# A change to a kernel

A Trainium2 kernel in raw Bass. Each change is traced through the code before it is run; then its result is given, and at the end why.

## The inputs

The reference program's inputs, by name, type and shape:

~~~text
L0_attn_hidden_states: float32 [4, 512, 128]
L0_attn_Wq: float32 [128, 128]
L0_attn_bq: float32 [128]
L0_attn_Wqa: float32 [128, 16]
L0_attn_bqa: float32 [16]
L0_attn_Wk: float32 [128, 128]
L0_attn_bk: float32 [128]
L0_attn_Wka: float32 [128, 16]
L0_attn_bka: float32 [16]
L0_attn_Wt: float32 [128, 128]
L0_attn_bt: float32 [128]
L0_ffn_w_gate: float32 [352, 128]
L0_ffn_w_up: float32 [352, 128]
L0_ffn_w_down: float32 [128, 352]
L0_c: float32 [4, 128]
L0_wmod: float32 [128, 768]
L1_attn_W_in: float32 [2, 512, 128]
L1_attn_conv_w: float32 [2, 256, 4]
L1_attn_conv_b: float32 [2, 256]
L1_attn_W_x: float32 [2, 40, 256]
L1_attn_W_dt: float32 [2, 256, 8]
L1_attn_b_dt: float32 [2, 256]
L1_attn_A_log: float32 [2, 256, 16]
L1_attn_D: float32 [2, 256]
L1_attn_W_out: float32 [2, 128, 256]
L1_ffn_router_w: float32 [8, 128]
L1_ffn_w1: float32 [8, 128, 512]
L1_ffn_b1: float32 [8, 512]
L1_ffn_w2: float32 [8, 512, 128]
L1_ffn_b2: float32 [8, 128]
L1_c: float32 [4, 128]
L1_wmod: float32 [128, 768]
~~~

## The kernel

This version passes the check below. Parts that the changes do not touch are left out, as marked.

~~~python
from contextlib import ExitStack
import numpy as np
import concourse.bass as bass
from concourse import mybir
ALU = mybir.AluOpType
ACT = mybir.ActivationFunctionType
AX = mybir.AxisListType.X
F32 = mybir.dt.float32
BF16 = mybir.dt.bfloat16
U32 = mybir.dt.uint32
P = 128
B, S, D = 4, 512, 128
TB = S // P
NT = B * TB
T = B * S
H = 16
DH = D // H
SCALE = 1.0 / DH ** 0.5
LN_EPS = 1e-5
GATE_MIN = 0.25
FF = 352
QB = 16
QMAX = 6.0
ROUND = 2.0 ** 22
ROUND_LOW = 2.0 ** 22 + 1.0
TIE_DOWN = 1.0 - 2.0 ** -24
L = 2
DI = 2 * D
IC = DI // P
NS = 16
KC = 4
DR = 8
E = 8
HID = 512
HC = HID // P
CAP = max(1, int(S * 2.0 / E) + 1)
V_CT = 0
V_BQ = V_CT + 2 * B
V_BK = V_BQ + 1
V_BQA = V_BK + 1
V_BKA = V_BQA + 1
V_CW = V_BKA + 1
V_CB = V_CW + L * IC * KC
V_BDT = V_CB + L * IC
V_AL = V_BDT + L * IC
V_DV = V_AL + L * IC * NS
NV = V_DV + L * IC
def turns(engine, count):
    yield 0
    with engine.Fori(1, count) as i:
        yield i
def after(engine, semaphore, value):
    if not isinstance(value, int) or value > 0:
        engine.wait_ge(semaphore, value)
class Chain:
    def __init__(self, engine, sem):
        self.engine, self.sem, self.count = engine, sem, 0
    def mark(self, ins):
        ins.then_inc(self.sem, 1)
        self.count += 1
        return self.count
    def need(self, value):
        self.engine.wait_ge(self.sem, value)
    def link(self, ins):
        self.need(self.mark(ins))
def adaln_kernel(nc, x_in, vecs_in, bt_in, b2_in, w_mod_in, w_attn_in, w_ffn_in, w_in_in, w_x_in, w_dt_in,
                 w_out_in, w_router_in, b1_in, w1_in, w2_in, xm_rows, out):
    with ExitStack() as ctx:
        def sb(name, shape, dt=F32):
            return ctx.enter_context(nc.sbuf_tensor(name, shape, dt))
        def sem(name):
            return ctx.enter_context(nc.semaphore(name))
        ps = ctx.enter_context(nc.psum_tensor("ps", [P, 8, 512], F32))
# ... lines 74 to 102 left out
        NQW = 6 * D + FF
# ... lines 104 to 119 left out
        KD = [P, P, FF - 2 * P]
        def x_flat(b):
            return x4[:, b % 2, :, :].rearrange("p t d -> p (t d)")
        def hid_flat(pair):
            return hid[:, pair % 2, :, :].rearrange("p t f -> p (t f)")
# ... lines 125 to 133 left out
        SP = S + KC - 1
        XD, DTP = [4, 5], [6, 6, 6, 0]
# ... lines 136 to 141 left out
        bc_parts = sb("bc_parts", [96, B, S], BF16)
        bc_mid = hs_all[0:2 * NS, 0:S].bitcast(BF16).rearrange("p (k s) -> p k s", k=2)
        bc_rest = hs_all[0:2 * NS, S:3 * S].rearrange("p (k s) -> p k s", k=2)
# ... lines 145 to 155 left out
        DT_AT = [4, 8, 12]
        LAG = 3
        SHARE = [3, 6, 9, 12, 15]
        NORMAL = [n for n in range(NS) if n not in SHARE]
        ROWS_AHEAD, INC_AHEAD, OUT_AT, Y_AT, SKIP_AT = 3, 3, 5, 2, 8
        DA_BUF = {n: i % 2 for i, n in enumerate(NORMAL)}
        HS_BUF = [n % 3 for n in range(NS - 1)] + [1]
# ... lines 163 to 165 left out
        YS, DBU, DAP, BB, CB, OUT = 0, 2, 4, 6, 7, 6
        def shares(n):
            return sum(m < n for m in SHARE)
        def normals(n):
            return n - shares(n)
        def rows_before(n):
            return n + sum(m < n + ROWS_AHEAD for m in SHARE)
        ROWS = NS + len(SHARE)
        def since(buf, n):
            return next(d for d in range(1, NS + 1) if buf.get((n - d) % NS) == buf[n])
        HS_SINCE = [since(dict(enumerate(HS_BUF)), n) for n in range(NS)]
        DA_SINCE = {n: since(DA_BUF, n) for n in NORMAL} | {n: since({m: 0 for m in SHARE}, n) for n in SHARE}
        MULT_SINCE = {n: since({m: 0 for m in NORMAL}, n) for n in NORMAL}
        INC_SINCE = {n: since({m: i % 2 for i, m in enumerate(SHARE)}, n) for n in SHARE}
        BE = B * E
        SLOTS = CAP - 1
# ... lines 182 to 194 left out
        AUX = 6
# ... lines 196 to 219 left out
        GRP = 2 * P + 2
        COL = [0, P, 2 * P + B, 3 * P + B]
# ... lines 222 to 229 left out
        XG, LIST, HH, YY = 0, 1, 2, 6
        LG_AT, YL_AT, YLT_AT = 128, 304, 340
        def chunk_at(e, c):
            return HC * e + c + (1 if e == E - 1 else 0)
        ld_vec, ld_attn, ld_bt = sem("ld_vec"), sem("ld_attn"), sem("ld_bt")
        ld_x, ld_mod = [sem(f"ld_x_{k}") for k in range(2)], [sem(f"ld_mod_{l}") for l in range(2)]
# ... lines 236 to 256 left out
        LN = ["m_in", "m_u0", "m_z", "m_conv", "m_u", "m_xd", "m_dtl", "m_hi", "m_r1", "m_mid", "m_lo", "m_dtp",
              "m_abs", "m_pos", "m_ln", "m_dt", "m_dtu"]
        sems = [{n: sem(f"{n}_{l}") for n in LN} for l in range(L)]
        c_bb, c_cb, c_bs, c_inc, c_da, c_cs, c_bm, c_scan, c_hc, c_sum, c_y, c_out, c_h = (sem(n) for n in (
            "c_bb", "c_cb", "c_bs", "c_inc", "c_da", "c_cs", "c_bm", "c_scan", "c_hc", "c_sum", "c_y", "c_out", "c_h"))
        pad_ready, decay_zero, diag_ready = sem("pad_ready"), sem("decay_zero"), sem("diag_ready")
        m_back, m_x = sem("m_back"), sem("m_x")
        ld_w = sem("ld_w")
# ... lines 265 to 276 left out
        def vec(col, n=1):
            return vecs[:, col:col + n]
# ... lines 279 to 314 left out
        def _(pool):
# ... lines 316 to 328 left out
            def blocks(ap):
                return ap.rearrange("p (n q) -> p n q", q=QB)
            def divide(q, k, buf, slot):
                n = buf.shape[1] // QB
                pool.wait_ge(q["q_scale"], k + 1)
                nc.gpsimd.tensor_tensor(blocks(buf), blocks(buf), q_inv[:, slot, 0:n].unsqueeze(2).to_broadcast([P, n, QB]),
                                        ALU.mult).then_inc(q["q_divided"], 1)
            def rescale(q, k, buf, mag, slot):
                n = buf.shape[1] // QB
                pool.wait_ge(q["q_rounded"], k + 1)
                nc.gpsimd.tensor_tensor(blocks(buf), blocks(mag), q_scale[:, slot, 0:n].unsqueeze(2).to_broadcast([P, n, QB]),
                                        ALU.mult).then_inc(q["q_done"], 1)
            def modulate_x(b):
                pool.wait_ge(f_xn, b + 1)
                chain.link(nc.gpsimd.tensor_tensor(x4[:, b % 2, :, :], x4[:, b % 2, :, :],
                                                   scale_b[:, b, :].unsqueeze(1).to_broadcast([P, TB, D]), ALU.mult))
                nc.gpsimd.tensor_tensor(x4[:, b % 2, :, :], x4[:, b % 2, :, :],
                                        shift_b[:, b, :].unsqueeze(1).to_broadcast([P, TB, D]), ALU.add).then_inc(f_h, 1)
# ... lines 347 to 364 left out
                    ins = nc.gpsimd.tensor_tensor(wd_gated[0:n, b, k, :], wdT[0:n, k, :], gates[0:n, 1, b, :], ALU.mult)
                ins.then_inc(f_wd, 1)
            modulate_x(1)
            for pair in range(2 * B + 1):
                b = pair // 2
                if pair % 2 == 0 and b + 1 < B:
                    divide(q_x, b + 2, x_flat(b + 1), 0)
                if pair < 2 * B:
                    divide(q_h, pair, hid_flat(pair), 1 + pair % 2)
                if pair:
                    rescale(q_h, pair - 1, hid_flat(pair - 1), mag_h[:, (pair - 1) % 2, :], 1 + (pair - 1) % 2)
                if pair % 2 == 0 and b + 1 < B:
                    rescale(q_x, b + 2, x_flat(b + 1), mag_x, 0)
                if pair % 2 and b + 2 < B:
                    modulate_x(b + 2)
            pool.wait_ge(ld_vec, 16)
            for k in range(L * IC):
                ins = nc.gpsimd.tensor_scalar(diag_d[:, k, :], ident[:], vec(V_DV + k), None, ALU.mult)
            ins.then_inc(diag_ready, 1)
            for l in range(L):
                q = sems[l]
                def dt_times_u(b):
                    pool.wait_ge(q["m_dt"], b + 1)
                    nc.gpsimd.tensor_tensor(dtuT[:, b, :, :], dtT[:, b, :, :], uT[:, b, :, :], ALU.mult).then_inc(q["m_dtu"], 1)
                dt_times_u(0)
                def rows_ready(b, n):
                    pool.wait_ge(c_bs, len(SHARE) * (l * B + b) + shares(n) + 1)
                    pool.wait_ge(q["m_dtu"], b + 1)
                    after(pool, c_scan, NS * (l * B + b) + n - INC_SINCE[n] + 1)
                def increments(b, n):
                    k = shares(n) % 2
                    nc.gpsimd.tensor_tensor(dbu[:, k, :, :], dtuT[:, b, :, :],
                                            b_row[:, k, :].unsqueeze(1).to_broadcast([P, IC, S]),
                                            ALU.mult).then_inc(c_inc, 1)
                for b in turns(pool, B):
                    for n in range(NS):
                        at = NS * (l * B + b) + n
                        if n + INC_AHEAD in SHARE:
                            rows_ready(b, n + INC_AHEAD)
                        pool.wait_ge(c_cs, at + 1)
                        after(pool, c_sum, at - 3)
                        pool.wait_ge(c_scan, at + 1)
                        nc.gpsimd.tensor_tensor(hc[:, n % 4, :, :], hs3[HS_BUF[n]].rearrange("p (i s) -> p i s", i=IC),
                                                c_row[:, n % 4, :].unsqueeze(1).to_broadcast([P, IC, S]),
                                                ALU.mult).then_inc(c_hc, 1)
                        if n + INC_AHEAD in SHARE:
                            increments(b, n + INC_AHEAD)
                        if isinstance(b, int) and n in DT_AT:
                            dt_times_u(1 + DT_AT.index(n))
            pool.wait_ge(m_x, B)
            nc.gpsimd.affine_select(out=lower, in_=ones[0:BE, 0:BE], compare_op=ALU.is_ge, fill=0.0, base=-1,
# ... lines 416 to 429 left out
            chain.link(nc.gpsimd.tensor_copy(aux[:, :, :, 2], score))
            chain.link(nc.gpsimd.tensor_tensor(gate_rest, score, aux[:, :, :, 2], ALU.subtract))
            chain.link(nc.gpsimd.tensor_copy(aux[:, :, :, 3], gate_rest))
            nc.gpsimd.tensor_tensor(aux[:, :, :, 4], gate_rest, aux[:, :, :, 3], ALU.subtract).then_inc(e_aux, 1)
            pool.wait_ge(e_hi, B)
            nc.gpsimd.tensor_tensor(x_rest, x_mod[:], x_parts[:, 0, :, :], ALU.subtract).then_inc(e_rest, 1)
            pool.wait_ge(e_rest, 1)
            pool.wait_ge(e_mid, 1)
            nc.gpsimd.tensor_tensor(x_parts[:, 2, :, :], x_rest, x_parts[:, 1, :, :], ALU.subtract).then_inc(e_lo, 1)
            pool.wait_ge(e_last, 1)
            pool.wait_ge(stored, 48)
# ... lines 441 to 459 left out
        def _(act):
# ... lines 461 to 465 left out
            def magnitudes(q, k, buf, mag):
                act.wait_ge(q["q_divided"], k + 1)
                nc.scalar.activation(mag, buf, ACT.Abs, scale=ROUND).then_inc(q["q_mag"], 1)
            def gate_rows(layer, rows, gate):
                act.wait_ge(mod_mm, 2 + layer)
                nc.scalar.copy(mod_rows[:, rows, :], ps[0:B, 7, 0:(4 - 2 * layer) * D].rearrange("p (j d) -> p j d", d=D))
                nc.scalar.activation(row_abs[:, 2 * layer:2 * layer + 2, :],
                                     ps[0:B, 7, 0:4 * D].rearrange("p (j d) -> p j d", d=D)[:, gate, :],
                                     ACT.Abs, scale=2.0).then_inc(mod_raw, 1)
            def modulated(b):
                act.wait_ge(norm_tr, b + 1)
                act.wait_ge(mod_col, 1)
                nc.scalar.activation(hT[:, b * S:(b + 1) * S], ps[:, b, :], ACT.Identity, bias=mod_cols[:, 0, b:b + 1],
                                     scale=mod_cols[:, 1, b:b + 1]).then_inc(hT_ready, 1)
            def keys(b):
                act.wait_ge(a_mk, b + 1)
                nc.scalar.activation(mkT[:, b * S:(b + 1) * S], ps[:, b, :], ACT.Identity, bias=vec(V_BK)).then_inc(a_mkT, 1)
            def exps(k, g, at):
                act.wait_ge(a_bias, 2 * k + g + 1)
                for b in range(2 * g, 2 * g + 2):
                    nc.scalar.activation(soft[:, b, :], ps[:, 4 + b, :], ACT.Exp, bias=sc4[:, at, b:b + 1], scale=SCALE,
                                         accum_out=sc4[:, at + 1, b:b + 1]).then_inc(a_exp_s, 1)
# ... lines 488 to 503 left out
            act.wait_ge(mod_bc, 1)
            nc.scalar.copy(gates[:, 0, :, :], ps[:, 0:B, 0:D]).then_inc(mod_done, 1)
            act.wait_ge(a_pooled, B)
            exps(1, 0, 9)
            nc.scalar.copy(shift_b[:], ps[:, 0:B, D:2 * D])
            nc.scalar.activation(scale_b[:], ps[:, 0:B, 2 * D:3 * D], ACT.Identity, bias=1.0)
            nc.scalar.copy(gates[:, 1, :, :], ps[:, 0:B, 3 * D:4 * D]).then_inc(mod_done, 1)
            exps(1, 1, 9)
            act.preload_act_table(ACT.Sqrt)
            act.wait_ge(f_wtr, 1)
            nc.scalar.copy(wgT, ps[:, 4:6, 0:FF]).then_inc(f_wT, 1)
            nc.scalar.copy(wdT[:, 0:2, :], ps[:, 6, 0:2 * P].rearrange("p (k d) -> p k d", k=2)).then_inc(f_wT, 1)
            nc.scalar.copy(wdT[0:KD[2], 2, :], ps[0:KD[2], 6, 2 * P:3 * P]).then_inc(f_wT, 1)
            def deviations(g):
                ts = slice(g * NT // 2, (g + 1) * NT // 2)
                act.wait_ge(stat_ready, NT + (g + 1) * NT // 2)
                nc.scalar.activation(std[:, ts], mv[:, ts, 1], ACT.Sqrt, bias=eps[:, 0:1]).then_inc(std_ready, 1)
            def normalise_x(b):
                act.wait_ge(nmr_ready, b // 2 + 1)
                after(act, f_tr, b - 1)
                for j in range(TB):
                    t = b * TB + j
                    ins = nc.scalar.activation(x4[:, b % 2, j, :], x_tok[:, t, :], ACT.Identity, bias=nmr[:, t:t + 1],
                                               scale=rstd[:, t:t + 1])
                ins.then_inc(f_xn, 1)
            def evacuate_x(b):
                act.wait_ge(f_tr, b + 1)
                after(act, f_gu, 2 * (b - 1))
                nc.scalar.copy(xqT[:, b % 2, :], ps[:, 0, :]).then_inc(f_xqT, 1)
            def evacuate_hidden(pair):
                act.wait_ge(f_htr, pair + 1)
                after(act, f_down, pair - 1)
                src = ps[:, 5:7, 0:3 * P].rearrange("p t (k n) -> p t k n", k=3)
                nc.scalar.copy(hqT[:, pair % 2, :, 0:2, :], src[:, :, 0:2, :])
                nc.scalar.copy(hqT[0:KD[2], pair % 2, :, 2, :], src[0:KD[2], :, 2, :]).then_inc(f_hqT, 1)
            deviations(0)
            normalise_x(0)
# ... lines 541 to 545 left out
            act.wait_ge(mod_bc, 2)
            nc.scalar.copy(gates[:, 2:4, :, :].rearrange("p g (h k) d -> p h k g d", h=2),
                           ps[:, 6:8, :].rearrange("p h (k g d) -> p h k g d", k=2, g=2)).then_inc(mod_done, 1)
            evacuate_x(0)
            for pair in range(2 * B):
# ... lines 551 to 554 left out
                if pair >= 2:
                    evacuate_hidden(pair - 2)
                if pair % 2 and b + 1 < B:
                    evacuate_x(b + 1)
                if pair % 2 == 0 and b + 1 < B:
                    act.wait_ge(q_x["q_done"], b + 2)
                    magnitudes(q_x, b + 2, x_flat(b + 1), mag_x)
                after(act, q_h["q_done"], pair - 1)
                magnitudes(q_h, pair, hid_flat(pair), mag_h[:, pair % 2, :])
                if pair % 2 and b + 2 < B:
                    normalise_x(b + 2)
            evacuate_hidden(2 * B - 2)
# ... lines 567 to 575 left out
            for l in range(L):
                q = sems[l]
                def softplus_exp(b):
                    act.wait_ge(q["m_abs"], b + 1)
                    nc.scalar.activation(splus[:, b, :, :], splus[:, b, :, :], ACT.Exp, scale=-1.0).then_inc(q["m_ln"], 1)
                def softplus_ln(b):
                    act.wait_ge(q["m_ln"], 2 * b + 1)
                    nc.scalar.activation(splus[:, b, :, :], splus[:, b, :, :], ACT.Ln, bias=1.0).then_inc(q["m_ln"], 1)
                if l:
                    act.wait_ge(c_sum, NS * B)
                for b in range(B + 2):
                    if b >= 2:
                        k = b % 2
                        act.wait_ge(q["m_xd"], b - 1)
                        after(act, q["m_dtp"], b - 2)
                        nc.scalar.copy(dt_low, ps[2 * NS:2 * NS + DR, XD[k], :]).then_inc(q["m_dtl"], 1)
                        nc.scalar.copy(bc_parts[0:2 * NS, b - 2, :], ps[0:2 * NS, XD[k], :]).then_inc(q["m_hi"], 1)
                    if b == B + 1:
                        softplus_ln(0)
                    if b < B:
                        act.wait_ge(q["m_in"], 2 * b + 1)
                        act.wait_ge(pad_ready, l + 1)
                        after(act, q["m_conv"], IC * (b - 1))
                        nc.scalar.copy(u_pad[:, b % 2, :, KC - 1:SP], ps[:, 0:2, :]).then_inc(q["m_u0"], 1)
                        after(act, q["m_u"], IC * (b - 1))
                        for i in range(IC):
                            ins = nc.scalar.activation(conv[:, b % 2, i, :], ps[:, i, :], ACT.Identity,
                                                       scale=vec(V_CW + (l * IC + i) * KC + KC - 1))
                        ins.then_inc(q["m_u0"], 1)
                    if b >= 2:
                        act.wait_ge(q["m_r1"], b - 1)
                        after(act, q["m_lo"], b - 3)
                        nc.scalar.copy(bc_mid[:, k, :], bc_rest[:, k, :]).then_inc(q["m_mid"], 1)
                        nc.scalar.copy(bc_parts[2 * NS:4 * NS, b - 2, :], bc_rest[:, k, :]).then_inc(q["m_mid"], 1)
                    if 0 < b <= B:
                        for i in range(IC):
                            act.wait_ge(q["m_conv"], IC * (b - 1) + i + 1)
                            nc.scalar.activation(uT[:, b - 1, i, :], conv[:, (b - 1) % 2, i, :], ACT.Silu,
                                                 bias=vec(V_CB + l * IC + i)).then_inc(q["m_u"], 1)
                    if b >= 2:
                        for i in range(IC):
                            act.wait_ge(q["m_pos"], IC * (b - 2) + i + 1)
                            ins = nc.scalar.activation(splus[:, b - 2, i, :], ps[:, DTP[b - 2] + i, :], ACT.Abs,
                                                       bias=vec(V_BDT + l * IC + i))
                        ins.then_inc(q["m_abs"], 1)
                    if b < B:
                        act.wait_ge(q["m_in"], 2 * b + 2)
                        nc.scalar.activation(zT[:, b, :, :], ps[:, 2:4, :], ACT.Silu).then_inc(q["m_z"], 1)
                    if b == B:
                        act.preload_act_table_set("natural_log_exp_and_others")
                        if l == 0:
                            nc.scalar.activation(a_neg[:].rearrange("p l i n -> p (l i n)"), vec(V_AL, L * IC * NS),
                                                 ACT.Exp).then_inc(a_exp, 1)
                        softplus_exp(0)
                act.wait_ge(decay_zero, l + 2)
                act.wait_ge(a_ready, 1)
                def store_h(b):
                    act.wait_ge(c_out, l * B + b)
                    cols = slice((b - 1) * S, b * S) if isinstance(b, int) else bass.ds((b - 1) * S, S)
                    nc.scalar.copy(h1T[:, cols], ps[:, OUT, :]).then_inc(c_h, 1)
                for b in turns(act, B):
                    for n in range(NS):
# ... lines 638 to 640 left out
                        after(act, c_scan, at - DA_SINCE[n] + 1)
                        after(act, c_hc, at - 3)
                        act.wait_ge(c_cb, ROWS * (l * B + b) + rows_before(n) + 1)
                        nc.scalar.copy(c_row[:, n % 4, :], ps[:, CB, :]).then_inc(c_cs, 1)
                        for i in range(IC):
                            decay = ps[:, DAP + i, 1:S] if n in SHARE else da[:, DA_BUF[n], i, 1:S]
                            ins = nc.scalar.activation(decay, dtT[:, b, i, 1:S], ACT.Exp, scale=a_neg[:, l, i, n:n + 1])
                        ins.then_inc(c_da, 1)
                        if n + ROWS_AHEAD in SHARE:
                            m = n + ROWS_AHEAD
                            act.wait_ge(c_cb, ROWS * (l * B + b) + rows_before(n) + 2)
                            after(act, c_scan, at + ROWS_AHEAD - INC_SINCE[m] + 1)
                            nc.scalar.copy(b_row[:, shares(m) % 2, :], ps[:, CB, :]).then_inc(c_bs, 1)
                        if n == OUT_AT + 1 and not isinstance(b, int):
                            store_h(b)
                        if isinstance(b, int) and n + 2 in DT_AT:
                            softplus_exp(1 + DT_AT.index(n + 2))
                            softplus_ln(1 + DT_AT.index(n + 2))
# ... lines 659 to 670 left out
            for b in range(B):
                act.wait_ge(e_xm, b + 1)
                bank = ps[:, b, :].rearrange("p (t d) -> p t d", t=TB)
                nc.scalar.copy(x_mod[:, b * TB:(b + 1) * TB, :], bank)
                nc.scalar.copy(x_parts[:, 0, b * TB:(b + 1) * TB, :], bank).then_inc(e_hi, 1)
            act.wait_ge(e_rest, 1)
            nc.scalar.copy(x_parts[:, 1, :, :], x_rest).then_inc(e_mid, 1)
            def inputs(e):
                act.wait_ge(e_gather, e + 1)
                after(act, e_h, HC * (e - 1))
                for g in range(2):
                    ins = nc.scalar.copy(xg[:, e % 2, COL[2 * g]:COL[2 * g] + 2 * P], ps[:, XG, 2 * g * P:2 * (g + 1) * P])
                ins.then_inc(e_xg, 1)
            inputs(0)
            act.wait_ge(l_tr, 1)
            nc.scalar.copy(xl, ps[:, YY + 1, 0:BE].rearrange("p (b e) -> p e b", b=B)).then_inc(l_xl, 1)
            for e in range(E):
                for c in range(HC):
# ... lines 689 to 703 left out
        def _(pe):
            def modulation_cols(layer, at, bank, first):
                for i, j in enumerate(at):
                    mm = nc.tensor.matmul(ps[:, bank, first + i * B:first + (i + 1) * B], w_mod[:, layer, j * D:(j + 1) * D],
                                          silu_c[:, layer * B:(layer + 1) * B], start=True, stop=True)
                return mm
            def modulation_rows(layer, first, cols):
                return nc.tensor.matmul(ps[0:B, 7, first:first + cols.stop - cols.start], silu_c[:, layer * B:(layer + 1) * B],
                                        w_mod[:, layer, cols], start=True, stop=True)
            def project(bank, sem_, lhsT, rhs):
                nc.tensor.matmul(ps[:, bank, :], lhsT, rhs, start=True, stop=True).then_inc(sem_, 1)
            def transposes(b):
                pe.wait_ge(xn_ready, TB * (b + 1))
                for j in range(TB):
                    mm = nc.tensor.transpose(ps[:, b, j * P:(j + 1) * P], xn[:, b * TB + j, :], ident[:])
                mm.then_inc(norm_tr, 1)
            def queries(b):
                pe.wait_ge(hT_ready, b + 1)
                if b == B - 1:
                    pe.wait_ge(mod_raw, 1)
                project(4 + b, a_mq, w_attn[:, 0, :], hT[:, b * S:(b + 1) * S])
            def query_scores(b):
                pe.wait_ge(a_mqT, b + 1)
                project(4 + b, a_score, w_attn[:, 1, :], mqT[:, b * S:(b + 1) * S])
            def attended(b):
                pe.wait_ge(a_pooled, B + b + 1)
                pe.wait_ge(mod_done, 2)
                for j in range(TB):
                    mm = nc.tensor.matmul(ps[:, b, j * P:(j + 1) * P], mqT[:, (b * TB + j) * P:(b * TB + j + 1) * P],
                                          wt_pooled[:, b, :], start=True, stop=True)
                mm.then_inc(a_out, 1)
# ... lines 735 to 789 left out
            def transpose_x(b):
                pe.wait_ge(q_x["q_done"], b + 2)
                after(pe, f_xqT, b)
                after(pe, a_x, B if b == 0 else 0)
                for j in range(TB):
                    mm = nc.tensor.transpose(ps[:, 0, j * P:(j + 1) * P], x4[:, b % 2, j, :], ident[:])
                mm.then_inc(f_tr, 1)
            def gate_and_up(pair):
                b, h = divmod(pair, 2)
                pe.wait_ge(f_xqT, b + 1)
                after(pe, f_silu, pair)
                after(pe, f_hid, pair)
                for i in range(2):
                    for j in range(2):
                        mm = nc.tensor.matmul(ps[:, 1 + 2 * i + j, 0:FF], xqT[:, b % 2, (2 * h + j) * P:(2 * h + j + 1) * P],
                                              wgT[:, i, :], start=True, stop=True)
                mm.then_inc(f_gu, 1)
            def transpose_hidden(pair):
                pe.wait_ge(q_h["q_done"], pair + 1)
                if pair == 0:
                    pe.wait_ge(mod_done, 3)
                after(pe, f_hqT, pair)
                for j in range(2):
                    for k, n in enumerate(KD):
                        mm = nc.tensor.transpose(ps[0:n, 5 + j, k * P:(k + 1) * P], hid[:, pair % 2, j, k * P:k * P + n],
                                                 ident[:])
                mm.then_inc(f_htr, 1)
            def down(pair):
                pe.wait_ge(f_hqT, pair + 1)
                pe.wait_ge(f_wd, B)
                after(pe, f_x, pair)
                for j in range(2):
                    for k, n in enumerate(KD):
                        mm = nc.tensor.matmul(ps[:, 7, j * P:(j + 1) * P], hqT[0:n, pair % 2, j, k, :],
                                              wd_gated[0:n, pair // 2, k, :], start=(k == 0), stop=(k == 2))
                mm.then_inc(f_down, 1)
# ... lines 826 to 847 left out
            for l in range(L):
                q = sems[l]
                src = [hT, h1T][l]
                def project_in(b, half):
                    if l:
                        pe.wait_ge(c_h, b + 1)
                    elif b == 0:
                        pe.wait_ge(hT_ready, B + 2 * (half + 1))
                    after(pe, q[["m_u0", "m_z"][half]], [2, 1][half] * b)
                    for i in range(IC):
                        mm = nc.tensor.matmul(ps[:, 2 * half + i, :], w_in[:, l, (2 * half + i) * P:(2 * half + i + 1) * P],
                                              src[:, b * S:(b + 1) * S], start=True, stop=True)
                    mm.then_inc(q["m_in"], 1)
# ... lines 861 to 882 left out
                pe.wait_ge(q["m_abs"], B - 1)
                pe.wait_ge(q["m_lo"], 1)
                def add_skip(b):
                    for i in range(IC):
                        nc.tensor.matmul(ps[:, YS + i, :], diag_d[:, l * IC + i, :], uT[:, b, i, :], start=False, stop=False)
                def add_state(at, n):
                    pe.wait_ge(c_hc, at + 1)
                    for i in range(IC):
                        mm = nc.tensor.matmul(ps[:, YS + i, :], ident[:], hc[:, n % 4, i, :], start=(n == 0),
                                              stop=(n == NS - 1))
                    mm.then_inc(c_sum, 1)
                def project_out(b):
                    for i in range(IC):
                        mm = nc.tensor.matmul(ps[:, OUT, :], w_out[:, l, i, :], y_sb[:, i, :], start=(i == 0),
                                              stop=(i == IC - 1 and l == 0))
                    if l:
                        cols = slice(b * S, (b + 1) * S) if isinstance(b, int) else bass.ds(b * S, S)
                        mm = nc.tensor.matmul(ps[:, OUT, :], ident[:], hT[:, cols], start=False, stop=True)
                    mm.then_inc(c_out, 1)
                def c_broadcast(b, n):
                    if (n - 1) % NS + ROWS_AHEAD in SHARE:
                        after(pe, c_bs, len(SHARE) * (l * B + b) + shares(n - 1 + ROWS_AHEAD) + 1)
                    else:
                        after(pe, c_cs, NS * (l * B + b) + n)
                    nc.tensor.matmul(ps[:, CB, :], row_sel[:, NS + n:NS + n + 1].to_broadcast([96, P]), bc_parts[:, b, :], start=True,
                                     stop=True).then_inc(c_cb, 1)
                pe.wait_ge(diag_ready, 1)
                for b in turns(pe, B):
                    for n in range(NS):
# ... lines 912 to 924 left out
                        if n == LAG:
                            after(pe, c_y, l * B + b)
                            if isinstance(b, int):
                                pe.wait_ge(q["m_abs"], B)
                                pe.wait_ge(q["m_lo"], B)
                        if n >= LAG:
                            add_state(at - LAG, n - LAG)
# ... lines 932 to 937 left out
                        if n == OUT_AT and not isinstance(b, int):
                            pe.wait_ge(c_y, l * B + b)
                            pe.wait_ge(c_bm, len(NORMAL) * (l * B + b) + normals(n + 1))
                            project_out(b - 1)
                for n in range(NS - LAG, NS):
# ... lines 943 to 993 left out
            def last_lists():
                pe.wait_ge(ld_last, 16)
                nc.tensor.transpose(ps[:, YY + 1, 0:BE], xl_rows, ident[0:BE, 0:BE]).then_inc(l_tr, 1)
                nc.tensor.matmul(ps[0:BE, YY, LG_AT:LG_AT + BE], last_at[:, 1:2].to_broadcast([BE, BE]), ident[0:BE, 0:BE],
                                 start=True, stop=True).then_inc(l_tr, 1)
            def hidden(e):
                pe.wait_ge(e_xg, e + 1)
                pe.wait_ge(e_xgl, min(e + 1, E - 1))
                for c in range(HC):
                    at = chunk_at(e, c)
                    after(pe, e_g, at - 1)
                    for g in range(2):
                        mm = nc.tensor.matmul(ps[:, HH + 2 * (at % 2) + g, 0:GRP], w1[:, e, c * P:(c + 1) * P], xg[:, e % 2, g * GRP:(g + 1) * GRP],
                                              start=True, stop=True)
                    mm.then_inc(e_h, 1)
            def last_hidden():
                at = HC * (E - 1)
                pe.wait_ge(l_xl, 1)
                pe.wait_ge(e_g, at - 1)
                for c in range(HC):
                    mm = nc.tensor.matmul(ps[:, HH + 2 * (at % 2), c * B:(c + 1) * B], w1[:, E - 1, c * P:(c + 1) * P],
                                          xl[:, E - 1, :], start=True, stop=True)
                mm.then_inc(e_h, 1)
            def last_outputs(e):
                own = slice(YL_AT + e, YL_AT + e + (B - 1) * E + 1, E)
                for c in range(HC):
                    src = gelu_last[:, c, :] if e == E - 1 else gelu[:, e % 2, c, 2 * P:2 * P + B]
                    mm = nc.tensor.matmul(ps[:, LIST, own], w2[:, e, c, :], src, start=(c == 0), stop=(c == HC - 1))
                return mm
            def outputs(e):
# ... lines 1024 to 1032 left out
                for pair in range(2):
                    after(pe, e_yd, 2 * e + pair - 1)
                    for j in range(2):
                        for c in range(HC):
                            mm = nc.tensor.matmul(ps[:, YY + pair, j * D:(j + 1) * D], gelu[:, e % 2, c, COL[2 * pair + j]:COL[2 * pair + j] + P],
                                                  w2[:, e, c, :], start=(c == 0), stop=(c == HC - 1))
                        if e == E - 2 and pair == 0 and j == 0:
                            pe.wait_ge(e_yld, 1)
                            nc.tensor.transpose(ps[0:BE, LIST, YLT_AT:YLT_AT + D], yl_cols, ident[:]).then_inc(e_yl, 1)
                    mm.then_inc(e_y, 1)
                    if e == E - 2 and pair == 0:
                        pe.wait_ge(e_yld, 2)
                        nc.tensor.matmul(ps[0:BE, LIST, 0:D], last_same, yl[:], start=True, stop=True).then_inc(e_yl, 1)
# ... lines 1046 to 1059 left out
        def _(dve):
            v = nc.vector
            chain = Chain(dve, dve_chain)
            def layer_norm_stats(first=0, count=NT):
                for t in range(first, first + count):
                    m = chain.mark(v.bn_stats(stats[:, t, :], x_tok[:, t, :]))
                for t in range(first, first + count):
                    chain.need(m - first - count + 1 + t)
                    v.bn_aggr(mv[:, t, :], stats[:, t, :]).then_inc(stat_ready, 1)
            def normalise(turn):
                dve.wait_ge(std_ready, turn)
                chain.link(v.reciprocal(rstd[:], std[:]))
                for t in range(NT):
                    v.tensor_scalar(xn[:, t, :], x_tok[:, t, :], mv[:, t, 0:1], rstd[:, t:t + 1], ALU.subtract,
                                    ALU.mult).then_inc(xn_ready, 1)
            def scales(q, buf, slot):
                n = buf.shape[1] // QB
                chain.link(v.tensor_reduce(q_amax[:, 0:n], buf.rearrange("p (n q) -> p n q", q=QB), AX, ALU.max,
                                           apply_absolute_value=True))
                chain.link(v.tensor_scalar(q_scale[:, slot, 0:n], q_amax[:, 0:n], 1.0 / QMAX, 1e-12, ALU.mult, ALU.max))
                chain.link(v.reciprocal(q_inv[:, slot, 0:n], q_scale[:, slot, 0:n]))
                v.tensor_scalar(q_inv[:, slot, 0:n], q_inv[:, slot, 0:n], TIE_DOWN, None, ALU.mult).then_inc(q["q_scale"], 1)
            def round_fp4(q, k, buf, mag):
                dve.wait_ge(q["q_divided"], k + 1)
                dve.wait_ge(q["q_mag"], k + 1)
                chain.link(v.scalar_tensor_tensor(buf, mag, ROUND_LOW, buf, ALU.max, ALU.add))
                v.scalar_tensor_tensor(mag, mag, ROUND_LOW, buf, ALU.max, ALU.subtract).then_inc(q["q_rounded"], 1)
            v.memset(da[:, :, :, 0:1], 0.0).then_inc(decay_zero, 1)
            for k in range(2):
# ... lines 1089 to 1094 left out
            def gate_signs(layer, rows):
                dve.wait_ge(mod_raw, 1 + layer)
                mine = slice(2 * layer, 2 * layer + 2)
                chain.link(v.tensor_scalar(row_sign[:, mine, :], mod_rows[:, rows, :], 0.0, 0.5, ALU.is_ge, ALU.subtract))
                v.scalar_tensor_tensor(mod_rows[:, rows, :], row_abs[:, mine, :], 2 * GATE_MIN, row_sign[:, mine, :],
                                       ALU.max, ALU.mult).then_inc(mod_row, 1)
# ... lines 1101 to 1105 left out
            def pool_max(k, g, at):
                mine = slice(2 * g, 2 * g + 2)
                for b in range(2 * g, 2 * g + 2):
                    dve.wait_ge(a_score, k * B + b + 1)
                    m = chain.mark(v.reduce_max(sc4[:, at, b:b + 1], ps[:, 4 + b, :], AX))
                chain.need(m)
                chain.link(v.tensor_scalar(sc4[:, at, mine], sc4[:, at, mine], SCALE, sc4[:, 0, k:k + 1],
                                           ALU.mult, ALU.add))
                v.tensor_scalar(sc4[:, at + 1, mine], sc4[:, at, mine], -1.0, sc4[:, 0, k:k + 1],
                                ALU.mult, ALU.add).then_inc(a_bias, 1)
            def pool_sum(k, g, src, at):
                mine = slice(2 * g, 2 * g + 2)
                for b in range(2 * g, 2 * g + 2):
                    dve.wait_ge(a_exp_s, k * B + b + 1)
                    m = chain.mark(v.tensor_tensor_reduce(weighted, soft[:, b, :], src[:, b * S:(b + 1) * S], 1.0, 0.0,
                                                          ALU.mult, ALU.add, sc4[:, at + 3, b:b + 1]))
                    chain.need(m)
                chain.link(v.reciprocal(sc4[:, at + 4, mine], sc4[:, at + 2, mine]))
                chain.link(v.tensor_tensor(sc4[:, at + 5, mine], sc4[:, at + 3, mine], sc4[:, at + 4, mine], ALU.mult))
            def key_weights(g):
                pool_sum(0, g, mqT, 1)
                for b in range(2 * g, 2 * g + 2):
                    v.tensor_scalar(wk_pooled[:, b, :], w_attn[:, 3, :], sc4[:, 6, b:b + 1], None,
                                    ALU.mult).then_inc(a_pooled, 1)
            def value_weights(g):
                pool_sum(1, g, mkT, 8)
                mine = slice(2 * g, 2 * g + 2)
                chain.link(v.tensor_tensor(sc4[:, 14, mine], sc4[:, 13, mine], sc4[:, 6, mine], ALU.mult))
                dve.wait_ge(mod_done, 1)
                for b in range(2 * g, 2 * g + 2):
                    chain.link(v.scalar_tensor_tensor(wt_pooled[:, b, :], w_attn[:, 4, :], sc4[:, 14, b:b + 1], ident[:],
                                                      ALU.mult, ALU.add))
                    v.tensor_tensor(wt_pooled[:, b, :], wt_pooled[:, b, :], gates[:, 0, b, :], ALU.mult).then_inc(a_pooled, 1)
# ... lines 1139 to 1159 left out
            def scales_x(b):
                dve.wait_ge(f_h, b + 1)
                dve.wait_ge(q_x["q_done"], b + 1)
                scales(q_x, x_flat(b), 0)
            def add_down(pair):
                dve.wait_ge(f_down, pair + 1)
                xh = x_tok[:, 2 * pair:2 * pair + 2, :]
                v.tensor_tensor(xh, xh, ps[:, 7, 0:2 * P].rearrange("p (t d) -> p t d", t=2), ALU.add).then_inc(f_x, 1)
# ... lines 1168 to 1176 left out
            for pair in range(2 * B):
# ... lines 1178 to 1184 left out
                scales(q_h, hid_flat(pair), 1 + pair % 2)
                if pair % 2 == 0 and 0 < b < B - 1:
                    scales_x(b + 1)
                if pair:
                    round_fp4(q_h, pair - 1, hid_flat(pair - 1), mag_h[:, (pair - 1) % 2, :])
                if pair % 2 == 0 and b + 1 < B:
                    round_fp4(q_x, b + 2, x_flat(b + 1), mag_x)
                if pair >= 2:
                    add_down(pair - 2)
            round_fp4(q_h, 2 * B - 1, hid_flat(2 * B - 1), mag_h[:, 1, :])
            add_down(2 * B - 2)
            add_down(2 * B - 1)
            dve.wait_ge(f_x, 2 * B)
            layer_norm_stats()
            dve.wait_ge(mod_done, 3)
            normalise(4)
            for l in range(L):
                q = sems[l]
                def softplus(b):
                    dve.wait_ge(q["m_ln"], 2 * b + 2)
                    dve.wait_ge(q["m_pos"], IC * (b + 1))
                    v.tensor_tensor(dtT[:, b, :, :], dtT[:, b, :, :], splus[:, b, :, :], ALU.add).then_inc(q["m_dt"], 1)
                if l:
                    dve.wait_ge(c_scan, B * NS)
                v.memset(u_pad[:, :, :, 0:KC - 1], 0.0).then_inc(pad_ready, 1)
                for b in range(B + 2):
                    if b >= 2:
                        k = b % 2
                        dve.wait_ge(q["m_hi"], b - 1)
                        after(dve, q["m_mid"], 2 * (b - 3))
                        after(dve, q["m_lo"], b - 3)
                        v.tensor_tensor(bc_rest[:, k, :], ps[0:2 * NS, XD[k], :], bc_parts[0:2 * NS, b - 2, :],
                                        ALU.subtract).then_inc(q["m_r1"], 1)
                        if b == B + 1:
                            if l == 0:
                                dve.wait_ge(a_exp, 1)
                                v.tensor_scalar(a_neg[:], a_neg[:], -1.0, None, ALU.mult).then_inc(a_ready, 1)
                            softplus(0)
                        dve.wait_ge(q["m_dtp"], b - 1)
                        for i in range(IC):
                            v.tensor_scalar(dtT[:, b - 2, i, :], ps[:, DTP[b - 2] + i, :], vec(V_BDT + l * IC + i), 0.0,
                                            ALU.add, ALU.max).then_inc(q["m_pos"], 1)
                    if b < B:
                        dve.wait_ge(q["m_u0"], 2 * b + 2)
                        marks = [0] * IC
                        for tap in range(KC - 1):
                            for i in range(IC):
                                if tap:
                                    chain.need(marks[i])
                                ins = v.scalar_tensor_tensor(conv[:, b % 2, i, :], u_pad[:, b % 2, i, tap:tap + S],
                                                             vec(V_CW + (l * IC + i) * KC + tap), conv[:, b % 2, i, :],
                                                             ALU.mult, ALU.add)
                                if tap < KC - 2:
                                    marks[i] = chain.mark(ins)
                                else:
                                    ins.then_inc(q["m_conv"], 1)
                    if b >= 2:
                        dve.wait_ge(q["m_mid"], 2 * (b - 1))
                        v.tensor_tensor(bc_parts[4 * NS:6 * NS, b - 2, :], bc_rest[:, k, :], bc_mid[:, k, :],
                                        ALU.subtract).then_inc(q["m_lo"], 1)
                v.memset(ps[:, DAP:DAP + IC, 0:1], 0.0).then_inc(decay_zero, 1)
                def gate_y(b):
                    dve.wait_ge(c_sum, NS * (l * B + b))
                    v.tensor_tensor(y_sb[:], ps[:, YS:YS + IC, :], zT[:, b - 1, :, :], ALU.mult).then_inc(c_y, 1)
                for b in turns(dve, B):
                    for n in range(NS):
                        at = NS * (l * B + b) + n
                        if n == Y_AT and not isinstance(b, int):
                            gate_y(b)
                        if n in NORMAL:
                            if n == 0:
                                dve.wait_ge(q["m_dtu"], b + 1)
                            dve.wait_ge(c_bb, len(NORMAL) * (l * B + b) + normals(n) + 1)
                            after(dve, c_scan, at - MULT_SINCE[n] + 1)
                            v.tensor_tensor(ps[:, DBU:DBU + IC, :], dtuT[:, b, :, :],
                                            ps[:, BB, :].unsqueeze(1).to_broadcast([P, IC, S]),
                                            ALU.mult).then_inc(c_bm, 1)
                        dve.wait_ge(c_da, at + 1)
                        after(dve, c_hc, at - HS_SINCE[n] + 1)
                        if n in NORMAL:
                            dve.wait_ge(c_bm, len(NORMAL) * (l * B + b) + normals(n) + 1)
                            decay = da[:, DA_BUF[n], :, :].rearrange("p i s -> p (i s)")
                            step = ps[:, DBU:DBU + IC, :].rearrange("p i s -> p (i s)")
                        else:
                            dve.wait_ge(c_inc, len(SHARE) * (l * B + b) + shares(n) + 1)
                            decay = ps[:, DAP:DAP + IC, :].rearrange("p i s -> p (i s)")
                            step = dbu[:, shares(n) % 2, :, :].rearrange("p i s -> p (i s)")
                        v.tensor_tensor_scan(hs3[HS_BUF[n]], decay, step, 0.0, ALU.mult, ALU.add).then_inc(c_scan, 1)
                        if isinstance(b, int) and n + 1 in DT_AT:
                            softplus(1 + DT_AT.index(n + 1))
                gate_y(B)
            for b in range(B):
                dve.wait_ge(m_back, b + 1)
                gated = dbu[:, b // 2, b % 2, :]
                chain.link(v.tensor_tensor(gated.rearrange("p (t d) -> p t d", t=TB),
                                           ps[:, b, :].rearrange("p (t d) -> p t d", t=TB),
                                           gates[:, 2, b, :].unsqueeze(1).to_broadcast([P, TB, D]), ALU.mult))
                xb = x_tok[:, b * TB:(b + 1) * TB, :].rearrange("p t d -> p (t d)")
                v.tensor_tensor(xb, xb, gated, ALU.add).then_inc(m_x, 1)
            dve.wait_ge(m_x, B)
            layer_norm_stats()
            normalise(5)
# ... lines 1287 to 1289 left out
            v.tensor_tensor(s_tok, flat, s_red[:, 0, :].unsqueeze(2).to_broadcast([P, NT, E]),
                            ALU.subtract).then_inc(e_sh, 1)
            dve.wait_ge(e_exp, 1)
            chain.link(v.reduce_sum(s_red[:, 0, :], s_tok, AX))
# ... lines 1294 to 1312 left out
            def picks(e):
                for b in range(B):
                    at, n = B * e + b, b * E + e
                    after(dve, e_at, at - 2 * B + 1)
                    v.tensor_tensor(pick[:, e % 2, b, :, :], slot_tok[:, :, n:n + 1].to_broadcast([P, TB, P]),
                                    slot_no[:].unsqueeze(1).to_broadcast([P, TB, P]), ALU.is_equal).then_inc(e_pick, 1)
            def lists(e):
                dve.wait_ge(e_at, B * (e + 1))
                cols = ps[:, LIST, B * e * AUX:B * (e + 1) * AUX].rearrange("p (b k) -> p b k", b=B)
                chain.link(v.reduce_sum(slot_at[:, e, :], cols[:, :, 0:2], AX))
                v.tensor_copy(slot_row[:, e, :], slot_at[:, e, :])
                v.reduce_sum(slot_gate[:, e, :], cols[:, :, 2:5], AX).then_inc(e_list, 1)
            def last_inputs(e):
                dve.wait_ge(l_xl, 1)
                after(dve, e_h, HC * (e - 1))
                v.tensor_copy(xg[:, e % 2, 2 * P:2 * P + B], xl[:, e, :]).then_inc(e_xgl, 1)
            def last_same_tokens():
                dve.wait_ge(l_tr, 2)
                v.tensor_scalar(last_same, ps[0:BE, YY, LG_AT:LG_AT + BE], last_at[:, 1:2], None,
                                ALU.is_equal).then_inc(l_list, 1)
            def last_targets():
                chain.link(v.tensor_tensor(last_lower, last_same, lower, ALU.mult))
                chain.link(v.reduce_max(last_to[:, 0:1], last_lower, AX))
                chain.link(v.tensor_tensor(last_to[:, 1:2], spare_row, last_at[:, 1:2], ALU.subtract))
                chain.link(v.scalar_tensor_tensor(last_to[:, 2:3], last_to[:, 1:2], last_to[:, 0:1], last_at[:, 1:2],
                                                  ALU.mult, ALU.add))
                v.tensor_copy(last_dst, last_to[:, 2:3]).then_inc(l_list, 1)
            def last_columns():
                dve.wait_ge(e_yl, 1)
                v.tensor_copy(yl_cols, ps[:, LIST, YL_AT:YL_AT + BE]).then_inc(e_yld, 1)
            def last_gated():
                dve.wait_ge(e_yl, 2)
                chain.link(v.tensor_tensor(yl[:], ps[0:BE, LIST, YLT_AT:YLT_AT + D], b2_be[:], ALU.add))
                v.scalar_tensor_tensor(yl[:], yl[:], top8[:, 0:1], gate_be[:], ALU.mult, ALU.mult).then_inc(e_yld, 1)
            def last_sums():
                dve.wait_ge(e_yl, 3)
                v.tensor_copy(yl_sum, ps[0:BE, LIST, 0:D]).then_inc(e_ylg, 1)
            def slot_sums(e, pair):
                dve.wait_ge(e_y, 2 * e + pair + 1)
                after(dve, e_yg, B * (e - 1) + 2 * pair + 2)
                v.tensor_tensor(yb[:, pair, :, :], ps[:, YY + pair, 0:2 * D].rearrange("p (j d) -> p j d", j=2),
                                b2[:, e, :].unsqueeze(1).to_broadcast([P, 2, D]), ALU.add).then_inc(e_yd, 1)
                dve.wait_ge(e_yd, 2 * e + pair + 1)
                dve.wait_ge(e_list, e + 1)
                for j in range(2):
                    b = 2 * pair + j
                    after(dve, added[b], 16 * (e - 1))
                    v.scalar_tensor_tensor(yg[:, e % 2, b, :], yb[:, pair, j, :], slot_gate[:, e, b:b + 1], gates[:, 3, b, :],
                                           ALU.mult, ALU.mult).then_inc(e_yg, 1)
# ... lines 1362 to 1415 left out
def kernel(**inputs):
    import concourse.bacc as bacc
    from concourse.bass_utils import run_bass_kernel_spmd
    nc = bacc.Bacc("TRN2", target_bir_lowering=False, num_devices=1)
    arrays = {n: np.ascontiguousarray(a) for n, a in _layout(inputs).items()}
    args = {n: nc.dram_tensor(n, a.shape, mybir.dt.from_np(a.dtype), kind="ExternalInput").ap()
            for n, a in arrays.items()}
    out = nc.dram_tensor("out", (T + B * E, D), F32, kind="ExternalOutput").ap()
    xm_rows = nc.dram_tensor("xm_rows", (T, D), F32, kind="Internal").ap()
    adaln_kernel(nc, *args.values(), xm_rows, out)
    r = run_bass_kernel_spmd(nc, [arrays], core_ids=[0])
    return r.results[0]["out"][:T].reshape(B, S, D)
~~~

## The check

Each version is built for the chip and then run in the instruction-level simulator with its race detector on. The run must end, and the outputs must be finite and agree with the reference within bounds. A version can fail by a data race, a semaphore race, a deadlock, NaN or inf, wrong values, a read of memory that it has not written, or a refusal by the build. The simulator fills memory that was never written with NaN and refuses most reads of bytes that still belong to an earlier tile. The race detector takes semaphore waits and drains, with what follows from them, as order. Queue order serves between TensorE's matmuls and transposes, except in the row-tile case below; on another engine it does not order a compute instruction's write after an earlier compute instruction's read, whatever the distance. It also counts as data races, when nothing orders them, two engines on one PSUM bank and 32-partition quadrant, reads included; two matmuls from different row tiles of one tiling mode into one bank and quadrant; and two Pool instructions in which different Q7 cores both read or both write the same 16 partitions, the cores being counted from each operand's start partition. A wait on an engine's compute instruction covers its earlier compute instructions. Most reads of SBUF or PSUM bytes last written under another tensor's name are refused, padding included.

## Change 1, to the kernel above

~~~diff
--- before.py
+++ after.py
@@ -386,7 +386,21 @@
                 def dt_times_u(b):
                     pool.wait_ge(q["m_dt"], b + 1)
                     nc.gpsimd.tensor_tensor(dtuT[:, b, :, :], dtT[:, b, :, :], uT[:, b, :, :], ALU.mult).then_inc(q["m_dtu"], 1)
-                dt_times_u(0)
+                if l == 0:
+                    pool.wait_ge(diag_ready, 1)
+                else:
+                    pool.wait_ge(c_hc, B * NS)
+                    pool.wait_ge(c_inc, B * len(SHARE))
+                for b in range(B):
+                    k = b % 2
+                    pool.wait_ge(q["m_mid"], b + 1)
+                    chain.link(nc.gpsimd.tensor_copy(bc_parts[2 * NS:4 * NS, b, :], bc_mid[:, k, :]))
+                    nc.gpsimd.tensor_tensor(bc_parts[4 * NS:6 * NS, b, :], bc_rest[:, k, :], bc_mid[:, k, :],
+                                            ALU.subtract).then_inc(q["m_lo"], 1)
+                    pool.wait_ge(q["m_lo"], b + 1)
+                    if b == B - 2:
+                        dt_times_u(0)
+                        pool.wait_ge(q["m_dtu"], 1)
                 def rows_ready(b, n):
                     pool.wait_ge(c_bs, len(SHARE) * (l * B + b) + shares(n) + 1)
                     pool.wait_ge(q["m_dtu"], b + 1)
@@ -606,7 +620,6 @@
                         act.wait_ge(q["m_r1"], b - 1)
                         after(act, q["m_lo"], b - 3)
                         nc.scalar.copy(bc_mid[:, k, :], bc_rest[:, k, :]).then_inc(q["m_mid"], 1)
-                        nc.scalar.copy(bc_parts[2 * NS:4 * NS, b - 2, :], bc_rest[:, k, :]).then_inc(q["m_mid"], 1)
                     if 0 < b <= B:
                         for i in range(IC):
                             act.wait_ge(q["m_conv"], IC * (b - 1) + i + 1)
@@ -1211,7 +1224,6 @@
                     if b >= 2:
                         k = b % 2
                         dve.wait_ge(q["m_hi"], b - 1)
-                        after(dve, q["m_mid"], 2 * (b - 3))
                         after(dve, q["m_lo"], b - 3)
                         v.tensor_tensor(bc_rest[:, k, :], ps[0:2 * NS, XD[k], :], bc_parts[0:2 * NS, b - 2, :],
                                         ALU.subtract).then_inc(q["m_r1"], 1)
@@ -1238,10 +1250,6 @@
                                     marks[i] = chain.mark(ins)
                                 else:
                                     ins.then_inc(q["m_conv"], 1)
-                    if b >= 2:
-                        dve.wait_ge(q["m_mid"], 2 * (b - 1))
-                        v.tensor_tensor(bc_parts[4 * NS:6 * NS, b - 2, :], bc_rest[:, k, :], bc_mid[:, k, :],
-                                        ALU.subtract).then_inc(q["m_lo"], 1)
                 v.memset(ps[:, DAP:DAP + IC, 0:1], 0.0).then_inc(decay_zero, 1)
                 def gate_y(b):
                     dve.wait_ge(c_sum, NS * (l * B + b))
~~~

### Trace

1. The diff, hunk by hunk.
 - Pool, start of each layer: `dt_times_u(0)` moves into a new loop over batches. The loop copies `bc_mid` into `bc_parts[32:64]` and subtracts `bc_mid` from `bc_rest` into `bc_parts[64:96]`, with `m_lo` on the subtract. New waits are `diag_ready`, or `c_hc` 64 and `c_inc` 20, then `m_mid`, `m_lo` and `m_dtu`.
 - ACT: the copy of `bc_rest` into `bc_parts[32:64]` goes, so `m_mid` rises by 1 per batch, not 2.
 - DVE: the wait on `m_mid` before writing `bc_rest` goes.
 - DVE: the subtract that gave `m_lo` goes, with its `m_mid` wait.

2. Semaphore counts. ACT gives `m_mid` 1, 2, 3, 4 for batches 0 to 3, and Pool waits `b + 1`, so batch 0 meets 1 and batch 3 meets 4. No printed line still uses `2 * (b - 1)`. Pool gives `m_lo` 1 to 4 as DVE did, and `m_lo` now has a single source. The counts agree.

3. Operands. Pool takes SBUF only: `bc_mid` and `bc_rest` at partitions 0 to 31 are SBUF views, and the outputs start at 32 and 64. Both inputs of the subtract start at partition 0. `bc_mid` is the bf16 copy of `bc_rest`, so `bc_parts[32:64]` gets the same values that ACT wrote. Both sources are written before `m_mid`: DVE writes `bc_rest` with `m_r1`, ACT waits for that and writes `bc_mid`. Legal, and written before the read.

4. Slot reuse in the prologue. DVE at b=4 (batch 2, slot 0) waits `m_lo` 1. That is batch 0's subtract; the linked copy before it is complete, and ACT's read of `bc_rest` is covered through `m_mid`, on which Pool waited. At b=5 (batch 3, slot 1) the wait is `m_lo` 2. ACT's write of `bc_mid` has the same `m_lo` waits, 1 and 2. The removed DVE wait on `m_mid` is implied.

5. Pool cores. The copy has core 0 read partitions 0-15 and write 32-47, and the subtract writes 64-79 from core 0, unlike a 128-partition instruction. The Trainium skill's GPSIMD page warns that consecutive Pool instructions are no barrier between the cores. Before the loop, `diag_ready` 1 covers the diagonal work in layer 0, and `c_hc` 64 with `c_inc` 20 covers layer 0's work in layer 1 (4·16 and 4·5). Copy to subtract is closed by `chain.link`. Subtract to the next Pool instruction is closed by `pool.wait_ge(q["m_lo"], b + 1)`. `dt_times_u(0)` to batch 3's copy is closed by `pool.wait_ge(q["m_dtu"], 1)`. Every pair has a wait.

6. Does the moved `dt_times_u(0)` make a cycle? Pool finishes batches 0 to 2, then waits `m_dt` 1. That comes from DVE's `softplus(0)` at b=5, after `m_hi` 4, `m_lo` 2 and `m_ln` 2. `m_ln` 2 comes from ACT's `softplus_ln(0)` at b=5, after `m_xd` 4 and `m_dtp` 3. ACT's `m_mid` 4 follows with `m_lo` 2 and `m_r1` 4, and DVE gives `m_r1` 4 before `softplus(0)`. None of these needs `m_lo` 4 in the printed lines; the PE's projection lines 861 to 882 are left out. Batch 3 then proceeds, and PE's `m_lo` B wait at `n == LAG` is met. No cycle shows.

7. Readers of `bc_parts`. PE waits `m_lo` 1 before its loop, which covers all three parts of batch 0 (the high part through `m_hi`, `m_r1`, `m_mid`). In trip 0 at n=3 it waits `m_lo` 4, before the later batches are read. Layer 1's Pool writes of `bc_parts` come after `m_mid` of that layer, behind ACT's `c_sum` 64, so after layer 0's use. Ordered.

8. Who else writes the bytes that Pool now reads? `bc_mid` is `hs_all[0:32, 0:512]` and `bc_rest` is `hs_all[0:32, 512:1536]`, and the scans write `hs3[HS_BUF[n]]`, with `HS_BUF` 0, 1, 2 for n=0, 1, 2. The definition of `hs3` is left out. Each buffer is IC·S = 1024 columns; three buffers laid over `hs_all` place `bc_mid` and `bc_rest[0]` in one and `bc_rest[1]` in the next. Is the scan of b=0, n=0 ordered after Pool's batch 3 reads?

9. Waits of DVE before that scan, with at=0. `m_dtu` 1: `dt_times_u(0)` is issued after batch 2 and before batch 3, so it covers Pool's batches 0 to 2 only. `c_hc`: `0 - 3 + 1` is negative, so `after` emits nothing. `c_bm` 1 is DVE's own multiply. `c_da` 1 is ACT's, whose printed waits are `decay_zero`, `a_ready` and `c_cb`, none of them on Pool's batch 3. `c_bb` 1 and `c_cb` come from PE, which had waited only `m_lo` 1; its `m_lo` B wait stands at `n == LAG`, that is n=3. Lines 912 to 924 and 638 to 640 are left out, but the wait at n=3 is the printed place where PE takes `m_lo` 4.

10. The same for n=1 and n=2. `HS_SINCE` is 3 for n=2, giving `2 - 3 + 1 = 0`, no wait; n=1 gives none either, since its last use is an earlier batch's. Both are in NORMAL, as SHARE starts at 3, so `c_inc`, which would bring Pool's progress, is first waited at n=3. So all three buffers can be written by scans with no printed order behind Pool's batch 3 copy and subtract, whichever buffer holds the views.

11. Was this closed before? The subtract sat on DVE, and the scan's wait on `c_bm`, a later DVE instruction, covered it. ACT's read of `bc_rest` was covered by DVE's wait on `m_mid` 8. Both covers went with the removed lines. Batch 3 reads `bc_mid[:, 1]` (columns 256 to 511) and `bc_rest[:, 1]` (columns 1024 to 1535) on Pool, while DVE's n=0 and n=1 scans write those columns. Nothing printed orders the two, and layer 1 repeats it.

12. Weighing. Counts, slots, Pool cores and deadlock close. The open pair is Pool's batch 3 reads of `bc_mid` and `bc_rest` against DVE's first scans into `hs_all`, a write after read across engines with no semaphore path. A detector that goes by waits should report it on any schedule; changed values would need an unlucky overlap. The forecast is a data race.

Verdict before the run: it fails with a data race (chance of passing: 8 in 100).

### Result

The version failed with a data race.

~~~text
RaceCondition: Single-core race (core 0)
WRITE(ps) without proper synchronization with prior op READ(ps) which is DVE instruction #331, but this WRITE is only synchronized with DVE instructions through #330.
Prior Instruction I-4926 : DVE TensorTensor wait:S[m_lo_0]>=2 out=[dt.float32@hs_all_set+1024:[[2048, 32], [1, 512]]] in=[dt.float32@ps_set+2560:[[4096, 32], [1, 512]], dt.bfloat16@bc_parts_set+1536:[[2048, 32], [1, 512]]] op=AluOpType.subtract  update:S[m_r1_0]++1
Current Instruction I-4935 : DVE Memset out=[dt.float32@ps_set+2048:[[4096, 128], [512, 2]]] mode=Const constant=0  update:S[decay_zero]++1
~~~

## Trying a fix

The current instruction is DVE's decay memset of PSUM banks 4 and 5, column 0 (offset 2048, step 512). The prior one, DVE #331, is batch 3's subtract at `b == B + 1`; it reads bank 5 (2560 = 5·512) and gives `m_r1_0` its fourth count. Queue order does not place a DVE write after an earlier DVE read. Formerly `dve.wait_ge(q["m_mid"], 2 * (b - 1))` waited for 8, which ACT reached only after `m_r1` 4. Change 1 removed that wait with the DVE subtract; its later waits in the prologue do not bring `m_r1` 4 back. Steps 9 to 11 found a second loss from the same removal: the first scans against Pool's batch 3 reads. The repair needs both orders. Waiting for `m_lo` B before the memset supplies them through Pool, `m_mid` 4 and `m_r1` 4; a wait on `m_r1` alone would leave the scans open.

~~~diff
--- before.py
+++ after.py
@@ -1251,4 +1251,5 @@
                                 else:
                                     ins.then_inc(q["m_conv"], 1)
+                dve.wait_ge(q["m_lo"], B)
                 v.memset(ps[:, DAP:DAP + IC, 0:1], 0.0).then_inc(decay_zero, 1)
                 def gate_y(b):
~~~

`m_lo` 4 follows Pool's last subtract and, through `m_mid` 4, the PSUM read that gives `m_r1` 4, so memset and scans are both ordered, in each layer. The new risk is a cycle: Pool needs `m_dt` 1 before batch 3, but DVE issues `softplus(0)` before the new wait, and ACT gives `m_mid` 4 before it waits for `decay_zero`. A remaining doubt is a lost cover in left-out PE lines. A pass is likely. Chance of passing: 88 in 100.

The patched version passed the check.

The run confirms that one `m_lo` wait orders the reported pair without a cycle; the patched version was not run on a chip. It cures the memset fault and, by the code, orders the first scans, which no message reported. The memset needed only `m_r1` 4, so the wait gives up overlap of it and the n=0 multiply with Pool's batch 3. The doubt about PE was a guess at left-out lines.

## Why change 1 failed

The check's rule decides: outside TensorE, queue order does not order a compute instruction's write after an earlier compute instruction's read, even on one engine. Before the change, the `m_mid` wait for the moved subtract protected the memset too.

On a chip this pair likely does no harm: the Trainium skill calls the VectorE queue strict FIFO, and other DVE operations stand between. The unordered Pool reads against the first scans cross engines, which a chip could meet.

The trace in hindsight. Right outcome by another cause: the trace blamed Pool's batch 3 reads against the first scans and did not examine the memset after the removed wait. Step 11 came closest, noting that `m_mid` 8 had been DVE's cover, but for ACT's read of `bc_rest`.

Step 9, "`0 - 3 + 1` is negative": `HS_SINCE[0]` is 4, since buffer 0 was last used at n=12, so the value is -3. Step 10, "`HS_SINCE` is 3 for n=2, giving `2 - 3 + 1 = 0`": it is 4, last used at n=14, giving -1. Neither emits a wait in layer 0. In layer 1 n=0, 1 and 2 wait for `c_hc` 61, 64 and 63, all of them counts of layer 0 that Pool gives before its batch 3 there, so the conclusions stand. Step 2, "No printed line still uses `2 * (b - 1)`", holds for `m_mid` only: `evacuate_x` has `after(act, f_gu, 2 * (b - 1))`. Step 8 supposes three buffers over `hs_all`, but the message gives `hs_all` rows of 2048 float32 elements, which hold only two float32 buffers of 1024 columns.

Step 12 names the scans as the one open pair, but the memset against DVE's own read of bank 5 was open too. The pair of steps 8 to 11 rests partly on the left-out `hs3`.

To carry over. When a change deletes a wait, list every earlier access, on any engine, which that wait had covered, and check each later conflicting access: to the same bytes, in SBUF or PSUM, and also the pairs that the check counts without shared bytes, such as two engines on one PSUM bank and 32-partition quadrant, reads included. Outside TensorE, do so even for a read and a later write on one queue.
